# A change to a kernel

A Trainium2 kernel in raw Bass. Each change is traced through the code before it is run; then its result is given, and at the end why.

## The inputs

From the reference program:

~~~python
kernel_name = 'mk_perceiver_d2_seqx_r4_fcc7f2'
~~~

The reference program's inputs, by name, type and shape:

~~~text
x: float32 [32, 64, 256]
ctx_1024: float32 [32, 256, 256]
itok_BxS_0_511: int32 [32, 64]
fside_SxS2_0: float32 [64, 256]
L0_xattn_w_kv_comp: float32 [256, 64]
L0_xattn_w_q_down: float32 [256, 96]
L0_xattn_w_q_up: float32 [96, 1024]
L0_xattn_w_q_rope: float32 [96, 1024]
L0_xattn_w_k_up: float32 [64, 1024]
L0_xattn_w_k_rope: float32 [64, 64]
L0_xattn_w_v_up: float32 [64, 1024]
L0_xattn_w_out: float32 [1024, 256]
L0_attn_W_in: float32 [1024, 256]
L0_attn_conv_w: float32 [512, 4]
L0_attn_conv_b: float32 [512]
L0_attn_W_x: float32 [96, 512]
L0_attn_W_dt: float32 [512, 64]
L0_attn_b_dt: float32 [512]
L0_attn_A_log: float32 [512, 16]
L0_attn_Dp: float32 [512]
L0_attn_W_out: float32 [256, 512]
L0_ffn_gate_w: float32 [64, 256]
L0_ffn_gate_b: float32 [64]
L0_ffn_w1: float32 [64, 176, 256]
L0_ffn_w2: float32 [64, 256, 176]
L0_ffn_w3: float32 [64, 176, 256]
L0_ffn_ws1: float32 [352, 256]
L0_ffn_ws2: float32 [256, 352]
L0_ffn_ws3: float32 [352, 256]
L1_xattn_Wq: float32 [16, 256, 16]
L1_xattn_bq: float32 [16, 16]
L1_xattn_Wk: float32 [16, 256, 16]
L1_xattn_bk: float32 [16, 16]
L1_xattn_Wv: float32 [16, 256, 16]
L1_xattn_bv: float32 [16, 16]
L1_xattn_Wo: float32 [256, 256]
L1_xattn_bo: float32 [256]
L1_attn_Wq: float32 [256, 256]
L1_attn_Wk: float32 [256, 256]
L1_attn_Wv: float32 [256, 256]
L1_attn_Wo: float32 [256, 256]
L1_ffn_w_router: float32 [256, 64]
L1_ffn_b_router: float32 [64]
L1_ffn_we_gate: float32 [64, 256, 128]
L1_ffn_we_up: float32 [64, 256, 128]
L1_ffn_we_down: float32 [64, 128, 256]
L1_ffn_ws_gate: float32 [256, 128]
L1_ffn_ws_up: float32 [256, 128]
L1_ffn_ws_down: float32 [128, 256]
~~~

## The kernel

This version passes the check below. Parts that the changes do not touch are left out, as marked.

~~~python
from contextlib import ExitStack
import numpy as np
import concourse.bass as bass
from concourse import mybir
F32 = mybir.dt.float32
I32 = mybir.dt.int32
U32 = mybir.dt.uint32
BF16 = mybir.dt.bfloat16
F16 = mybir.dt.float16
ALU = mybir.AluOpType
ACT = mybir.ActivationFunctionType
AX_X = mybir.AxisListType.X
P = 128
B, S, D = 32, 64, 256
SK = 256
T = B * S
# ... lines 17 to 21 left out
HD, KVC, QC, RD = 64, 64, 96, 64
LOOK = 3
KROWS = B * SK
DI, NST, DTR, KC = 512, 16, 64, 4
NCH = DI // P
GT = 512
NG = T // GT
# ... lines 29 to 38 left out
class Stage:
    def __init__(self, nc, name):
        self.nc, self.name, self.ctx, self.sems = nc, name, ExitStack(), {}
    def sb(self, name, shape, dt=F32):
        return self.ctx.enter_context(self.nc.sbuf_tensor(f"{self.name}_{name}", shape, dt))
    def ps(self, name, shape):
        return self.ctx.enter_context(self.nc.psum_tensor(f"{self.name}_{name}", shape, F32))
    def sem(self, name, u=0):
        if (name, u) not in self.sems:
            self.sems[name, u] = self.nc.alloc_semaphore(f"{self.name}_{name}{u}")
        return self.sems[name, u]
def bc(ap, shape):
    return ap.broadcast_to(shape)
class RowStats:
# ... lines 53 to 59 left out
    def vector_stats(self, v):
        st, X = self.st, self.e["X"]
# ... lines 62 to 84 left out
class LayerNorm(RowStats):
# ... lines 86 to 91 left out
    def vector_tile(self, v, p, u):
        st, X, t = self.st, self.e["X"], 2 * p + u
# ... lines 94 to 111 left out
def pipelined(eng, front, back, n=NT // 2):
# ... lines 113 to 121 left out
def in_steps(eng, parts, n, R, order=None):
# ... lines 123 to 139 left out
def stage_mla(nc, e, d):
    st = Stage(nc, "a")
    sb, ps, sem = st.sb, st.ps, st.sem
    X, ident = e["X"], e["ident"]
# ... lines 144 to 149 left out
    with st.ctx:
# ... lines 151 to 160 left out
        rows = sb("rows", [P, 2, NT])
# ... lines 162 to 202 left out
        NXL = 4
        ctx_v = d["ctxT"].rearrange("(g b) p k n -> g p b k n", b=2)
        tab_v = table[0:KROWS, :].rearrange("(g j p) c -> g p j c", p=P, j=4)
        with nc.Block() as block:
            @block.sync
            def _(sp):
                for n in range(2):
                    for dst, src in LOADS[n]:
                        sp.dma_start(dst, src).then_inc(sem("weights", n), 16)
# ... lines 212 to 218 left out
                for dst, src in LOADS[2]:
                    sp.dma_start(dst, src).then_inc(sem("weights", 2), 16)
# ... lines 221 to 249 left out
            def _(a):
                for n in range(NXL):
                    lo, hi = n * NT // NXL, (n + 1) * NT // NXL
                    a.dma_start(X[:, lo:hi, :], d["x"].rearrange("(t p) d -> p t d", p=P)[:, lo:hi, :]).then_inc(sem("x", n), 16)
                a.dma_start(ident[:, :], d["ident"]).then_inc(sem("ident"), 16)
                a.wait_ge(sem("wk_prod"), 1)
                for k in range(KD):
                    a.activation(wk[:, k, KVC:W2], psk[:, 0, k * RD:(k + 1) * RD], ACT.Copy).then_inc(sem("wk_copied"), 1)
                a.wait_ge(sem("wq_prod"), 1)
                a.wait_ge(sem("weights", 1), W_ALL[1])
                for k in range(2):
                    a.activation(wq[:, 8 * k:8 * k + 8, 0:KVC], psk[0:QC, 2 + k, :].rearrange("p (h c) -> p h c", h=8),
                                 ACT.Copy).then_inc(sem("wq_copied"), 1)
                ln.scalar_std(a)
                with a.Fori(0, NT // 2) as p:
                    for u in range(2):
                        a.wait_ge(sem("keys_done", u), p + 1)
                        a.wait_ge(sem("tab_stored", u), 16 * p)
                        a.activation(tab[:, u, :, 0:KVC], psk[:, u, :].rearrange("p (j c) -> p j c", j=4)[:, :, 0:KVC],
                                     ACT.Copy).then_inc(sem("nope", u), 1)
                a.wait_ge(sem("mean_done"), 1)
                a.activation(mrow[:, :], psT[0:B, 0:W2], ACT.Copy, scale=1.0 / SK).then_inc(sem("mean_copied"), 1)
                a.wait_ge(sem("mean_copied"), 1)
                a.dma_start(table[KROWS:KROWS + B, :], mrow[:, :]).then_inc(sem("mean_stored"), 16)
                a.wait_ge(sem("mean_stored"), 16)
                a.wait_ge(sem("ident"), 16)
# ... lines 276 to 286 left out
            def _(v):
# ... lines 288 to 307 left out
                v.tensor_tensor(idx[:, :, :], idx[:, :, :], bc(rows[:, 0, None, :], [P, LOOK, NT]), ALU.add).then_inc(sem("seg"), 1)
                v.tensor_tensor(good[:, 0, :], good[:, 0, :], none[:, 0, :], ALU.add).then_inc(sem("seg"), 1)
                v.wait_ge(sem("seg"), 13)
                v.tensor_tensor(none[:, 1, :], rows[:, 1, :], idx[:, 0, :], ALU.subtract).then_inc(sem("seg"), 1)
# ... lines 312 to 319 left out
                with v.Fori(0, NT // 2) as p:
                    for u in range(2):
# ... lines 322 to 327 left out
                        v.tensor_tensor(ra[:, u, 1, :, 0:hf], kr[:, :, hf:RD], sink[:, :, 0:hf], ALU.mult).then_inc(sem("ra", u), 1)
                        v.tensor_tensor(ra[:, u, 1, :, hf:RD], kr[:, :, 0:hf], sink[:, :, hf:RD], ALU.mult).then_inc(sem("ra", u), 1)
                        v.wait_ge(sem("ra", u), 3 * p + 3)
                        v.tensor_tensor(tab[:, u, :, KVC:W2], ra[:, u, 0], ra[:, u, 1], ALU.add).then_inc(sem("rope", u), 1)
# ... lines 332 to 334 left out
        with nc.Block() as block:
# ... lines 336 to 341 left out
            def _(g):
# ... lines 343 to 350 left out
                def rope(t):
# ... lines 352 to 355 left out
                    g.tensor_tensor(kra[:, u, 0], kk, bc(cosq[:, None, :], [P, LOOK, RD]), ALU.mult).then_inc(sem("kra"), 1)
                    g.tensor_tensor(kra[:, u, 1, :, 0:hf], kk[:, :, hf:RD], bc(sinq[:, None, 0:hf], [P, LOOK, hf]), ALU.mult).then_inc(sem("kra"), 1)
                    g.tensor_tensor(kra[:, u, 1, :, hf:RD], kk[:, :, 0:hf], bc(sinq[:, None, hf:RD], [P, LOOK, hf]), ALU.mult).then_inc(sem("kra"), 1)
                    g.wait_ge(sem("kra"), 3 * t + 3)
                    g.tensor_tensor(kk, kra[:, u, 0], kra[:, u, 1], ALU.add).then_inc(sem("kr"), 1)
                def weighted(t):
# ... lines 362 to 365 left out
                    for j in range(LOOK):
                        g.tensor_tensor(ol[:, u, j], bc(probs[:, u, j, :, None], [P, H, KVC]),
                                        bc(kg[:, t % KR, j:j + 1, 0:KVC], [P, H, KVC]), ALU.mult).then_inc(sem("ol"), 1)
# ... lines 369 to 376 left out
            def _(pe):
                def wo_part(r):
                    if r:
                        pe.wait_ge(sem("wo_copied"), r)
                    for i in range(4):
                        h = 4 * r + i
                        lo = D * (i // 2)
# ... lines 384 to 446 left out
            def _(a):
                def wo_part(r):
                    a.wait_ge(sem("wo_prod"), r + 1)
                    a.activation(wo[:, 2 * r:2 * r + 2, :], psm[:, :].rearrange("p (n d) -> p n d", n=2), ACT.Copy).then_inc(sem("wo_copied"), 1)
                def normed(t):
                    if t >= 2:
                        a.wait_ge(sem("t_done"), t - 1)
                    a.activation(xs[:, t % 2, :], X[:, t, :], ACT.Identity, bias=ln.bias[:, t:t + 1], scale=ln.rstd[:, t:t + 1]).then_inc(sem("xs"), 1)
                def rows(t):
# ... lines 456 to 458 left out
                    a.activation(xts[:, t % 2].rearrange("p k n -> p (k n)"), psT[:, 0:D], ACT.Copy).then_inc(sem("xts"), 1)
                def down(t):
# ... lines 461 to 463 left out
                    a.activation(qc[:, t % 2, :], psT[0:QC, D:D + P], ACT.Copy, scale=SCALE).then_inc(sem("qc"), 1)
# ... lines 465 to 472 left out
                def exps(t):
                    a.wait_ge(sem("shifted"), t + 1)
                    w = e3[:, t % 2].rearrange("p a j h -> p (a j h)")
                    a.activation(w, w, ACT.Exp).then_inc(sem("exp"), 1)
                def turned(t, b):
# ... lines 478 to 480 left out
                    a.activation(oT[:, t % 2, 4 * b:4 * b + 4, :].rearrange("p n c -> p (n c)"), psm[:, :], ACT.Copy).then_inc(sem("oT", b), 1)
# ... lines 482 to 504 left out
            def _(v):
                def products(t, b):
# ... lines 507 to 513 left out
                    for j in range(LOOK):
                        v.tensor_tensor(prod[:, u, b, j], q, bc(kg[:, t % KR, j:j + 1, :], [P, HH, W2]), ALU.mult).then_inc(sem("prod"), 1)
                def sums(t, b):
# ... lines 517 to 519 left out
                    lo = 1 if b else 2
                    v.tensor_reduce(raw[:, t % 2, b, lo:LOOK, :], prod[:, t % 2, b, lo:LOOK], AX_X, ALU.add).then_inc(sem("red"), 1)
                def by_head(x):
                    return x.rearrange("p a j h -> p a h j")
                def shifted(t):
# ... lines 525 to 529 left out
                    v.tensor_tensor(s_p[:, u], raw[:, u], bc(seen_p[:, t, None, :, None], [P, 2, LOOK, HH]), ALU.add).then_inc(sem("seen"), 1)
# ... lines 531 to 533 left out
                    v.tensor_tensor(e3[:, u], s_p[:, u], bc(mx[:, u, 0, :, None, :], [P, 2, LOOK, HH]), ALU.subtract).then_inc(sem("shifted"), 1)
# ... lines 535 to 545 left out
                def added(t):
                    v.wait_ge(sem("y_done"), t + 1)
                    v.tensor_tensor(X[:, t, :], X[:, t, :], aux[:, 0:D], ALU.add).then_inc(sem("x_added"), 1)
                for t in STEPS:
# ... lines 550 to 558 left out
                        products(t, 1)
                    if tile(t - 3):
                        added(t - 3)
                    if tile(t):
                        sums(t, 1)
def stage_mamba(nc, e, d):
    st = Stage(nc, "b")
    sb, ps, sem = st.sb, st.ps, st.sem
    X, ident = e["X"], e["ident"]
# ... lines 568 to 574 stand in the diff
        convw, convb = sb("convw", [P, NCH, KC]), sb("convb", [P, NCH])
        cdiag = sb("cdiag", [P, NCH, KC, P])
        wx = sb("wx", [P, NCH, DTR + 2 * NST])
        wdt, bdt = sb("wdt", [DTR, DI]), sb("bdt", [P, NCH])
        A, Dp = sb("A", [P, NCH, NST]), sb("Dp", [P, NCH])
        wout = sb("wout", [P, NCH, D])
# ... lines 581 to 598 stand in the diff
                 (wx[:, :, :], d["b_wx"]), (wdt[:, :], d["b_wdt"]), (bdt[:, :], d["b_bdt"]),
# ... lines 600 to 612 stand in the diff
            first = [(at[r], n, r) for n, at in table.items() for r in range(len(at)) if at[r] < NU]
            return [(n, 0, r) for i, n, r in sorted(first, key=lambda f: f[0])]
        turn = {}
        for piece in ahead(PE_AT) + [q for u in range(NU * NG) for q in due(PE_AT, u // NU, u % NU)] + [("O", NG - 1, t) for t in range(4)]:
            turn[piece] = len(turn)
        def bank(name, g, r):
            return turn[name, g, r] % 2, turn[name, g, r] // 2
        def pe_takes(pe, name, g, r):
            s, k = bank(name, g, r)
            if k:
                pe.wait_ge(sem("psw_free", s), k)
            return s
        def reader_takes(eng, name, g, r):
            s, k = bank(name, g, r)
            eng.wait_ge(sem("psw_ready", s), k + 1)
            return s
        def taken(eng, name, g, r):
            s, k = bank(name, g, r)
            eng.wait_ge(sem("psw_free", s), k + 1)
        with nc.Block() as block:
            @block.sync
            def _(sp):
# ... lines 635 to 648 stand in the diff
                    if name == "T":
                        pe.wait_ge(sem("xs"), 4 * g + 2 * r + 2)
                        s = pe_takes(pe, name, g, r)
                        for j in range(2):
                            for k in range(KD):
                                mm = pe.transpose(psw[:, s, (2 * k + j) * P:(2 * k + j + 1) * P], xs[:, j, k * P:(k + 1) * P], ident[:, :])
                    elif name in "XZ":
                        for t in range(2):
                            taken(pe, "T", g, t)
                        pe.wait_ge(sem("weights"), W_ALL)
                        s, c = pe_takes(pe, name, g, r), r + NCH * (name == "Z")
                        for k in range(KD):
                            mm = pe.matmul(psw[:, s, :], win[:, k, c * P:(c + 1) * P], xnT[:, k, :], start=(k == 0), stop=(k == KD - 1))
                    elif name == "V":
                        taken(pe, "X", g, r)
                        pe.wait_ge(sem("pads"), 2)
# ... lines 665 to 671 stand in the diff
                        for c in range(NCH):
                            mm = pe.matmul(psw[0:DTR + 2 * NST, s, :], wx[:, c, :], xc[:, g % 2, c, :], start=(c == 0), stop=(c == NCH - 1))
                    elif name == "D":
# ... lines 675 to 703 stand in the diff
            def _(a):
                ln.scalar_std(a)
                a.wait_ge(sem("weights"), W_ALL)
                a.activation(A[:, :, :], A[:, :, :], ACT.Exp).then_inc(sem("A_exp"), 1)
                a.wait_ge(sem("ln_bias"), 1)
                a.wait_ge(sem("pads"), 2)
                def piece(name, g, r):
                    if name == "N":
                        t, n = 4 * g + r, 2 * g + r // 2 - 1
                        if n >= 0:
                            s, k = bank("T", n // 2, n % 2)
                            a.wait_ge(sem("psw_ready", s), k + 1)
                        a.activation(xs[:, r % 2, :], X[:, t, :], ACT.Identity, bias=ln.bias[:, t:t + 1], scale=ln.rstd[:, t:t + 1]
                                     ).then_inc(sem("xs"), 1)
                    elif name == "T":
                        s = reader_takes(a, name, g, r)
                        if g and r == 0:
                            zs, zk = bank("Z", g - 1, NCH - 1)
                            a.wait_ge(sem("psw_ready", zs), zk + 1)
                        a.activation(xnT[:, :, 2 * r * P:2 * (r + 1) * P], psw[:, s, :].rearrange("p (k n) -> p k n", k=KD), ACT.Copy
# ... lines 724 to 730 stand in the diff
                        if g >= 2:
                            a.wait_ge(sem("yz"), NCH * (g - 1))
                        a.activation(xc[:, g % 2, r, :], psw[:, s, :], ACT.Identity, bias=convb[:, r:r + 1]).then_inc(sem("psw_free", s), 1)
                    elif name == "S":
                        for c in range(NCH):
                            taken(a, "V", g, c)
                        a.activation(xc[:, g % 2], xc[:, g % 2], ACT.Silu).then_inc(sem("silu"), 1)
# ... lines 738 to 747 stand in the diff
                            a.wait_ge(sem("delta"), NCH * (g - 1) + r + 1)
                            a.wait_ge(sem("dx"), NCH * (g - 1) + r + 1)
                            a.wait_ge(sem("dA"), NU * (g - 1) + NQ * (r + 1))
                        a.activation(delta[:, r, :], psw[:, s, :], ACT.Relu, bias=bdt[:, r:r + 1])
                        if r == NCH - 1:
                            a.wait_ge(sem("delta"), NCH * g + 1)
                        a.activation(th[:, r % (NCH - 1), :], psw[:, s, :], ACT.Abs, bias=bdt[:, r:r + 1]).then_inc(sem("psw_free", s), 1)
                    elif name == "L":
                        tv = th[:, 0:1, :] if r == 0 else th[:, :, :]
                        for c in (0,) if r == 0 else (1, 2, 3):
                            taken(a, "D", g, c)
# ... lines 759 to 764 stand in the diff
                            a.wait_ge(sem("yz"), NCH * (g - 1) + r + 1)
                        a.activation(z[:, r, :], psw[:, s, :], ACT.Copy).then_inc(sem("psw_free", s), 1)
                    elif name == "G":
# ... lines 768 to 778 stand in the diff
                        a.wait_ge(sem("delta"), NCH * g + c + 1)
                        a.wait_ge(sem("A_neg"), 1)
                    if u >= DB:
                        a.wait_ge(sem("scan"), u - DB + 1)
# ... lines 783 to 822 stand in the diff
                ln.vector_stats(v)
                ln.vector_bias(v)
                v.wait_ge(sem("weights"), W_ALL)
# ... lines 826 to 854 stand in the diff
                    v.wait_ge(sem("gate"), g + 1)
                    v.scalar_tensor_tensor(psy[:, k % 2, :], xc[:, g % 2, c, :], Dp[:, c:c + 1], psy[:, k % 2, :], ALU.mult, ALU.add
                                           ).then_inc(sem("y"), 1)
                    v.wait_ge(sem("y"), k + 1)
                    if g and c == 0:
                        reader_takes(v, "O", g - 1, 3)
                    v.tensor_tensor(yz[:, c, :], z[:, c, :], psy[:, k % 2, :], ALU.mult).then_inc(sem("yz"), 1)
# ... lines 862 to 875 stand in the diff
                    added(NG - 1, t)
def stage_moe(nc, e, d, layer):
    st = Stage(nc, f"m{layer}")
    sb, ps, sem = st.sb, st.ps, st.sem
    X, ident = e["X"], e["ident"]
    capped = layer == 0
    K = K0 if capped else K1
    NB_ = E if capped else NB1
    NHB = 2 if capped else 1
    CW = [P, P, HB0 + I0B] if capped else [F1, F1]
    SI = SI0 if capped else F1
    SBW = [min(P, SI - P * n) for n in range(SB0 if capped else 1)]
    NSB = len(SBW)
    xn, y = d[f"xn{layer}"], d[f"y{layer}"]
    R = 8
    with st.ctx:
# ... lines 892 to 904 left out
        with r.ctx:
# ... lines 906 to 923 left out
            before = r.sb("before", [P, NT + 1, E])
# ... lines 925 to 942 left out
            with nc.Block() as block:
                @block.sync
                def _(sp):
                    for dst, src in LOADS:
                        sp.dma_start(dst, src).then_inc(rs("weights"), 16)
# ... lines 948 to 986 left out
                def _(a):
                    ln.scalar_std(a)
                    def rows(p, u):
                        a.wait_ge(rs("logits", u), p)
                        ln.scalar_tile(a, p, u, xnT[:, :, bass.ds(P * (2 * p + u), P)])
                        a.activation(xts[:, u], ln.banks[u][:, 0:D].rearrange("p (k n) -> p k n", k=KD), ACT.Copy).then_inc(rs("xts", u), 1)
                    def logits(p, u):
                        a.wait_ge(rs("logits", u), p + 1)
                        carry_waits(a, rs("passed_act"))
                        a.activation(sc[:, bass.ds(2 * p + u, 1), :].rearrange("p o e -> p (o e)"), psc[:, 8 * u, :], ACT.Copy).then_inc(rs("logits_out", u), 1)
                    in_steps(a, [rows, logits], NT // 2, 2)
                    if capped:
                        a.wait_ge(rs("shifted"), 1)
                        a.activation(ex[:, :, :], sc[:, :, :], ACT.Exp).then_inc(rs("exp"), 1)
                    else:
                        for u in range(2):
                            a.wait_ge(rs("logits_out", u), NT // 2)
                        a.activation(ex[:, :, :], sc[:, :, :], ACT.Exp, scale=-1.0).then_inc(rs("exp"), 1)
                @block.vector
                def _(v):
# ... lines 1007 to 1029 left out
                    if capped:
                        step(v.tensor_reduce(row[:, 0, :], sc[:, :, :], AX_X, ALU.max))
                        v.tensor_tensor(sc[:, :, :], sc[:, :, :], bc(row[:, 0, :, None], NE), ALU.subtract).then_inc(rs("shifted"), 1)
# ... lines 1033 to 1068 left out
                    for k in range(K):
                        v.tensor_tensor(oh[:, :, k, :], bc(iota[:, None, :], NE), bc(topf[:, :, k:k + 1], NE), ALU.is_equal).then_inc(rs("oh"), 1)
# ... lines 1071 to 1126 left out
        with x.ctx:
# ... lines 1128 to 1139 left out
            with nc.Block() as block:
# ... lines 1141 to 1157 left out
                def _(g):
                    def rows(b):
# ... lines 1160 to 1165 left out
                    def outputs(b):
                        j, n = b % R, b // R
                        g.wait_ge(xs("yb", b % 2), b // 2 + 1)
                        g.indirect_dma_start(out=y, out_offset=bass.IndirectOffsetOnAxis(ap=dest[:, b:b + 1], axis=0), in_=yb[:, j, :],
                                             in_offset=None, bounds_check=T * K - 1, oob_is_err=False).then_inc(xs("y_stored", j), 16)
# ... lines 1171 to 1180 left out
                def _(pe):
# ... lines 1182 to 1188 left out
                    def hidden(p, j):
# ... lines 1190 to 1193 left out
                        for n in range(len(CW)):
                            lo = sum(CW[:n])
# ... lines 1196 to 1213 left out
                def _(a):
                    def rows(p, j):
# ... lines 1216 to 1218 left out
                        a.activation(xe[:, u].rearrange("p k n -> p (k n)"), psx[u][:, 0:D], ACT.Copy).then_inc(xs("xe", u), 1)
# ... lines 1220 to 1227 left out
                    def store(p, j):
                        u = j % 2
                        a.wait_ge(xs("yb", u), used(p, j) + 1)
                        a.dma_start(y.rearrange("(b p) d -> b p d", p=P)[bass.ds(R * p + j, 1)].rearrange("o p d -> (o p) d"), yb[:, j, :]).then_inc(xs("y_stored", j), 16)
# ... lines 1232 to 1261 left out
        with c.ctx:
# ... lines 1263 to 1266 left out
            sgs, hs = c.sb("sgs", [P, 2, GT]), c.sb("hs", [P, 2, NSB, GT])
# ... lines 1268 to 1335 left out
                        v.tensor_tensor(hs[0:w, g % 2, n, :], sgs[0:w, m % 2, :], pgu[m % 2][0:w, 1, :], ALU.mult).then_inc(cs("hs"), 1)
# ... lines 1337 to 1371 left out
def stage_cross(nc, e, d):
    st = Stage(nc, "x")
    sb, ps, sem = st.sb, st.ps, st.sem
    X, ident = e["X"], e["ident"]
# ... lines 1376 to 1378 left out
    with st.ctx:
        wq, wk, wv, wo = (sb(n, [P, KD, D]) for n in ("wq", "wk", "wv", "wo"))
        bq, bk, bv = (sb(n, [P, F2]) for n in ("bq", "bk", "bv"))
        bo, one = sb("bo", [1, D]), sb("one", [1, P])
# ... lines 1383 to 1452 left out
        with nc.Block() as block:
# ... lines 1454 to 1461 left out
            def _(g):
# ... lines 1463 to 1469 left out
                def probs(b, h):
                    g.wait_ge(sem("rsum"), 2 * b + h + 1)
                    half = s[:, b % 2, 4 * h:4 * h + 4, :]
# ... lines 1473 to 1484 left out
            def _(pe):
# ... lines 1486 to 1518 left out
                def outputs(b):
# ... lines 1520 to 1523 left out
                        pe.wait_ge(sem("taken"), b)
                    if b // 2:
                        pe.wait_ge(sem("x_added"), b // 2)
                    for f in range(F2):
                        for t in range(2):
                            for r in range(NR):
                                lo = f * P + 32 * r
# ... lines 1531 to 1534 left out
                    pe.wait_ge(sem("taken"), 2 * p + 2)
# ... lines 1536 to 1608 left out
            def _(v):
                def scores(b, h):
# ... lines 1611 to 1617 left out
                    half = slice(4 * h, 4 * h + 4)
                    v.tensor_scalar(nm[:, b % 2, half], mx[:, b % 2, half], -ISC, None, ALU.mult).then_inc(sem("nm"), 1)
                def sums(b, h):
                    v.wait_ge(sem("exp"), 2 * b + h + 1)
                    half = slice(4 * h, 4 * h + 4)
# ... lines 1623 to 1628 left out
                def take(b):
# ... lines 1630 to 1633 left out
                    if b:
                        v.wait_ge(sem("taken"), b)
                    v.tensor_scalar(ov[:, :, :], po[:, :, 0, :], bm[:, 0:1], None, ALU.mult).then_inc(sem("first"), 1)
                    v.wait_ge(sem("first"), b + 1)
                    v.scalar_tensor_tensor(oT[:, p % 2, :, S * u:S * u + S], po[:, :, 1, :], bm[:, 1:2], ov[:, :, :], ALU.mult, ALU.add
                                           ).then_inc(sem("taken"), 1)
                def finish(p):
                    v.wait_ge(sem("y_done"), p + 1)
                    v.tensor_tensor(X[:, p, :], X[:, p, :], psO[:, D:2 * D], ALU.add).then_inc(sem("x_added"), 1)
# ... lines 1643 to 1664 left out
def stage_self(nc, e, d):
    st = Stage(nc, "s")
    sb, ps, sem = st.sb, st.ps, st.sem
    X, ident = e["X"], e["ident"]
# ... lines 1669 to 1671 left out
    with st.ctx:
# ... lines 1673 to 1699 left out
        with nc.Block() as block:
            @block.sync
            def _(sp):
                for dst, src in LOADS:
                    sp.dma_start(dst, src).then_inc(sem("weights"), 16)
                sp.wait_ge(sem("weights"), W_ALL)
            @block.gpsimd
            def _(g):
                g.wait_ge(sem("weights"), W_ALL)
                def queries(t):
# ... lines 1710 to 1716 left out
                    g.tensor_tensor(qblk[:, t % 2].rearrange("p f b h n -> p (f b) h n"), bc(qr[:, :].rearrange("p (o n) -> p o n", n=S)[:, :, None, :], [P, 4, 2, S]),
                                    bc(bm[:, None, :, None], [P, 4, 2, S]), ALU.mult).then_inc(sem("qblk"), 1)
# ... lines 1719 to 1723 left out
                def shifted(t):
                    g.wait_ge(sem("max"), t + 1)
                    g.tensor_tensor(heads(t), heads(t), bc(stat(t, 0), [P, 4 * NR, S]), ALU.subtract).then_inc(sem("shifted"), 1)
                def probs(t):
                    g.wait_ge(sem("rsum"), t + 1)
                    g.tensor_tensor(heads(t), heads(t), bc(stat(t, 2), [P, 4 * NR, S]), ALU.mult).then_inc(sem("probs"), 1)
# ... lines 1730 to 1746 left out
            def _(pe):
                pe.wait_ge(sem("weights"), W_ALL)
                def rows(t):
# ... lines 1750 to 1800 left out
                def outputs(t):
# ... lines 1802 to 1804 left out
                    if t:
                        pe.wait_ge(sem("taken"), t)
                    for b in range(2):
                        for f in range(F2):
                            for r in range(NR):
                                lo = f * P + 32 * r
# ... lines 1811 to 1813 left out
                def project(t):
                    pe.wait_ge(sem("taken"), t + 1)
# ... lines 1816 to 1846 left out
            def _(a):
# ... lines 1848 to 1850 left out
                def normed(t):
                    if t >= 2:
                        a.wait_ge(sem("t_done"), t - 1)
                    a.activation(xs[:, t % 2, :], X[:, t, :], ACT.Identity, bias=ln.bias[:, t:t + 1], scale=ln.rstd[:, t:t + 1]).then_inc(sem("xs"), 1)
                def rows(t):
# ... lines 1856 to 1858 left out
                    a.activation(xnT[:, t % 2].rearrange("p k n -> p (k n)"), psQ[:, D:2 * D], ACT.Copy).then_inc(sem("xnT"), 1)
# ... lines 1860 to 1868 left out
                def exps(t):
                    a.wait_ge(sem("shifted"), t + 1)
                    a.activation(heads(t), heads(t), ACT.Exp, scale=ISC).then_inc(sem("exp"), 1)
                def turned(t, h):
# ... lines 1873 to 1875 left out
                    a.activation(pT[:, t % 2, 4 * h:4 * h + 4].rearrange("p h n -> p (h n)"), psP[:, h, :], ACT.Copy).then_inc(sem("pT", h), 1)
# ... lines 1877 to 1898 left out
            def _(v):
# ... lines 1900 to 1902 left out
                def rope(t, n, done, out):
# ... lines 1904 to 1907 left out
                    v.tensor_tensor(ra[:, n].rearrange("p m (o x) -> p m o x", x=S), psQ[:, :].rearrange("p (m o x) -> p m o x", m=2, x=S),
                                    bc(turns[:, :, None, :], shape), ALU.mult).then_inc(sem("rq" if n == 0 else "rk"), 1)
# ... lines 1910 to 1913 left out
                def masked(t):
# ... lines 1915 to 1917 left out
                    v.tensor_tensor(s[:, t % SB].rearrange("p r f b k -> p r (f b) k"), psS[:, :, 0:4 * S].rearrange("p r (o k) -> p r o k", k=S),
                                    bc(causal[:, None, None, :], [P, NR, 4, S]), ALU.add).then_inc(sem("masked"), 1)
# ... lines 1920 to 1926 left out
                def take(t):
# ... lines 1928 to 1930 left out
                    if t:
                        v.wait_ge(sem("taken"), t)
# ... lines 1933 to 1937 left out
                    ins.then_inc(sem("taken"), 1)
                def added(t):
                    v.wait_ge(sem("y_done"), t + 1)
                    v.tensor_tensor(X[:, t, :], X[:, t, :], psQ[:, 0:D], ALU.add).then_inc(sem("x_added"), 1)
# ... lines 1942 to 1961 left out
def build(nc, d, out, stages):
    ctx = ExitStack()
    with ctx:
        X = ctx.enter_context(nc.sbuf_tensor("X", [P, NT, D], F32))
        ident = ctx.enter_context(nc.sbuf_tensor("ident", [P, P], F32))
# ... lines 1967 to 1971 left out
def rope_tables(pos, dim, base=10000.0):
    half = dim // 2
# ... lines 1974 to 1977 left out
def layout(i):
# ... lines 1979 to 1993 left out
    f["wqd"] = c(i["L0_xattn_w_q_down"].reshape(KD, P, QC).transpose(1, 0, 2))
    f["qrope"] = c(i["L0_xattn_w_q_rope"].reshape(QC, H, RD))
    ck, sk = rope_tables(np.arange(SK), RD)
    f["cosk"] = c(np.tile(ck.reshape(2, P, RD), (2, 1, 1)).transpose(1, 0, 2))
    f["sink"] = c(np.tile(sk.reshape(2, P, RD), (2, 1, 1)).transpose(1, 0, 2))
    cq, sq = rope_tables(np.arange(P) % S, RD)
    f["cosq"], f["sinq"] = cq, -sq
    b = np.arange(T).reshape(NT, P).T // S
    f["rows"] = c(np.stack([b * SK, KROWS + b], 1).astype(np.float32))
# ... lines 2003 to 2009 stand in the diff
    f["b_dp"] = c(i["L0_attn_Dp"].reshape(NCH, P).T)
    f["b_wout"] = c(i["L0_attn_W_out"].T.reshape(NCH, P, D).transpose(1, 0, 2))
    f["iota_e"] = np.arange(E, dtype=np.float32)
    f["iota_n"] = np.arange(NB1, dtype=np.float32)
    f["slot_base"] = np.arange(E, dtype=np.float32) * CAP0
    f["iota_b"] = c(np.arange(2 * P, dtype=np.float32).reshape(2, P).T)
    f["tokid"] = c(np.arange(T, dtype=np.int32).reshape(NT, P).T)
    f["ltri"] = np.triu(np.ones((P, P), np.float32), 1)
# ... lines 2018 to 2043 left out
    f["pair_mask"] = (np.arange(P)[:, None] // HK % 2 == np.arange(2)).astype(np.float32)
    f["half_mask"] = (np.arange(P)[:, None] // S == np.arange(2)).astype(np.float32)
    swap = np.arange(D).reshape(H, 2, HK // 2)[:, ::-1].reshape(D)
    for n in "qk":
        w = i[f"L1_attn_W{n}"]
        f[f"s_w{n}"], f[f"s_w{n}s"] = c(by_row(w.T)), c(by_row(w[swap].T))
    f["s_wv"], f["s_wo"] = c(by_row(i["L1_attn_Wv"].T)), c(by_row(i["L1_attn_Wo"].T))
    cs, sn = rope_tables(np.arange(S), HK)
    f["s_cos"], f["s_sin"] = c(np.tile(cs.T, (P // HK, 1))), c(np.tile(sn.T, (P // HK, 1)))
# ... lines 2053 to 2059 stand in the diff
    import concourse.bacc as bacc
    from concourse.bass_utils import run_bass_kernel_spmd
    nc = bacc.Bacc("TRN2", target_bir_lowering=False, num_devices=1)
    arrays = layout({k: np.asarray(v) for k, v in inputs.items()})
    d = {n: nc.dram_tensor(f"in_{n}", a.shape, mybir.dt.from_np(a.dtype), kind="ExternalInput").ap()
         for n, a in arrays.items()}
    for n, (shape, dt) in SCRATCH.items():
        d[n] = nc.dram_tensor(f"scratch_{n}", shape, dt).ap()
    out = nc.dram_tensor("out_x", [T, D], F32, kind="ExternalOutput").ap()
# ... lines 2069 to 2071 left out
~~~

## The check

Each version is built for the chip and then run in the instruction-level simulator with its race detector on. The run must end, and the outputs must be finite and agree with the reference within bounds. A version can fail by a data race, a semaphore race, a deadlock, NaN or inf, wrong values, a read of memory that it has not written, or a refusal by the build. The simulator fills memory that was never written with NaN and refuses most reads of bytes that still belong to an earlier tile.

## Change 1, to the kernel above

~~~diff
--- before.py
+++ after.py
@@ -568,7 +568,7 @@
     NB, CQ = GT // S, 2
     NQ = NST // CQ
     NU = NQ * NCH
-    HB, DB = 6, 4
+    HB, DB = 5, 4
     LP = S + KC - 1
     with st.ctx:
         win = sb("win", [P, KD, 2 * DI])
@@ -581,18 +581,21 @@
         ln = RowStats(st, e)
         xs = sb("xs", [P, 2, D])
         xnT = sb("xnT", [P, KD, GT])
-        xcp = sb("xcp", [P, NCH, NB, LP])
+        xcp = sb("xcp", [P, 2, NB, LP])
         xc = sb("xc", [P, 2, NCH, GT])
         z = sb("z", [P, NCH, GT])
         th = sb("th", [P, NCH - 1, GT])
         delta = sb("delta", [P, NCH, GT])
         dbc = sb("dbc", [DTR + 2 * NST, GT])
-        bcb = sb("bcb", [P, 2, NST, GT])
-        dA = sb("dA", [P, DB, CQ, GT])
-        h = sb("h", [P, HB, CQ, GT])
+        ccb = sb("ccb", [P, NQ, CQ * GT])
+        dA = sb("dA", [P, DB, NB, CQ, S])
+        h = sb("h", [P, HB, NB, CQ, S])
         yz = sb("yz", [P, NCH, GT])
-        pdx = ps("pdx", [P, 2, GT])
-        pbx = ps("pbx", [P, CQ, GT])
+        dx = sb("dx", [P, GT])
+        dxT = sb("dxT", [P, 2, NB // 2, P])
+        id2 = sb("id2", [P, S])
+        diag = sb("diag", [P, 2, NB // 2, NST, S])
+        pbx = ps("pbx", [P, 2, CQ * GT])
         psy = ps("psy", [P, 2, GT])
         psw = ps("psw", [P, 2, GT])
         LOADS = [(win[:, :, :], d["b_win"]), (convw[:, :, :], d["b_convw"]), (convb[:, :], d["b_convb"]),
@@ -600,13 +603,15 @@
                  (A[:, :, :], d["b_alog"]), (Dp[:, :], d["b_dp"]), (wout[:, :, :], d["b_wout"])]
         W_ALL = 16 * len(LOADS)
         rows = d["bc_rows"]
-        PE_AT = {"Z": (32, 33, 34, 35), "T": (4, 7), "O": (69, 70, 72, 73), "X": (10, 11, 13, 15), "V": (12, 14, 16, 18),
-                 "B": (22,), "D": (25, 28, 29, 30)}
-        ACT_AT = {"N": (6, 6, 9, 9), "T": (9, 12), "X": (15, 16, 18, 20), "V": (17, 19, 21, 23), "S": (24,), "B": (27,),
-                  "D": (30, 33, 34, 35), "L": (30, 36), "Z": (37, 38, 39, 40), "G": (41,)}
-        POOL_AT = {"A": (28, 35, 36, 37)}
-        DVE_AT = {"O": (71, 72, 74, 75)}
-        YZ, PDX = 2, 3
+        PE_AT = {"T": (4, 6), "X": (8, 9, 11, 13), "V": (10, 12, 14, 16), "B": (20,), "R": (22,), "D": (23, 26, 28, 30),
+                 "F": (29, 36, 44, 52), "Z": (15, 27, 31, 35), "O": (69, 70, 72, 73)}
+        ACT_AT = {"N": (4, 4, 8, 8), "T": (8, 10), "X": (12, 13, 15, 17), "V": (14, 16, 18, 20), "S": (21,), "B": (24,),
+                  "D": (27, 30, 32, 34), "L": (27, 35), "F": (33, 40, 48, 56), "Z": (19, 31, 35, 39), "G": (40,)}
+        POOL_AT = {"A": (26, 34, 35, 36), "M": (26, 35, 42, 50)}
+        DVE_AT = {"R": (23, 23, 24, 24), "O": (70, 71, 73, 74)}
+        YZ = 3
+        def by_half(x, b):
+            return x.rearrange("p (r b l) -> p b r l", r=2, l=S)[:, b]
         def due(table, g, i):
             return [(n, q, r) for n, at in table.items() for q in range(NG) for r in range(len(at)) if NU * (q - 1) + at[r] == NU * g + i]
         def ahead(table):
@@ -635,14 +640,11 @@
                 for dst, src in LOADS:
                     sp.dma_start(dst, src).then_inc(sem("weights"), 16)
                 for g in range(NG):
-                    sp.wait_ge(sem("rows_stored"), 16 * (g + 1))
+                    sp.wait_ge(sem("rows_stored"), 16 * CQ * (g + 1))
                     for nq in range(NQ):
                         if g:
                             sp.wait_ge(sem("hc"), NU * g - NQ + nq + 1)
-                        for k in range(2):
-                            src = rows[g:g + 1, k * NST + CQ * nq:k * NST + CQ * nq + CQ, :].rearrange("o n t -> (o n t)")
-                            sp.dma_start(bcb[:, k, CQ * nq:CQ * nq + CQ].rearrange("p n t -> p (n t)"), src.partition_broadcast(P)
-                                         ).then_inc(sem("bcast", nq), 16)
+                        sp.dma_start(ccb[:, nq, :], rows[g:g + 1, nq, :].rearrange("o t -> (o t)").partition_broadcast(P)).then_inc(sem("bcast", nq), 16)
             @block.tensor
             def _(pe):
                 def piece(name, g, r):
@@ -665,7 +667,7 @@
                         pe.wait_ge(sem("cdiag"), NCH * KC)
                         s = pe_takes(pe, name, g, r)
                         for k in range(KC):
-                            mm = pe.matmul(psw[:, s, :], cdiag[:, r, k, :], xcp[:, r, :, k:k + S], start=(k == 0), stop=(k == KC - 1))
+                            mm = pe.matmul(psw[:, s, :], cdiag[:, r, k, :], xcp[:, r % 2, :, k:k + S], start=(k == 0), stop=(k == KC - 1))
                     elif name == "B":
                         pe.wait_ge(sem("silu"), g + 1)
                         s = pe_takes(pe, name, g, r)
@@ -675,29 +677,60 @@
                         taken(pe, "B", g, 0)
                         s = pe_takes(pe, name, g, r)
                         mm = pe.matmul(psw[:, s, :], wdt[:, r * P:(r + 1) * P], dbc[0:DTR, :], start=True, stop=True)
+                    elif name == "R":
+                        taken(pe, "B", g, 0)
+                        s = pe_takes(pe, name, g, r)
+                        for b in range(NB // 2):
+                            mm = pe.transpose(psw[:, s, 2 * NST * b:2 * NST * (b + 1)], by_half(dbc[DTR:DTR + 2 * NST, :], b), ident[DTR:DTR + 2 * NST, DTR:DTR + 2 * NST])
+                    elif name == "F":
+                        k = NCH * g + r
+                        pe.wait_ge(sem("dx"), k + 1)
+                        s = pe_takes(pe, name, g, r)
+                        for b in range(NB // 2):
+                            mm = pe.transpose(psw[:, s, P * b:P * (b + 1)], by_half(dx[:, :], b), ident[:, :])
                     elif name == "O":
                         pe.wait_ge(sem("yz"), NCH * (g + 1))
                         s = pe_takes(pe, name, g, r)
                         for c in range(NCH):
                             mm = pe.matmul(psw[:, s, 0:D], yz[:, c, r * P:(r + 1) * P], wout[:, c, :], start=(c == 0), stop=(c == NCH - 1))
                     mm.then_inc(sem("psw_ready", s), 1)
-                def summed(g, i):
-                    u, c, nq = NU * g + i, i // NQ, i % NQ
+                def spread(u):
+                    g, k, nq = u // NU, u // NQ, u % NQ
+                    taken(pe, "F", g, k % NCH)
+                    taken(pe, "R", g, 0)
+                    if u >= 2:
+                        pe.wait_ge(sem("scan"), u - 1)
+                    for b in range(NB // 2):
+                        for r in range(2):
+                            half, lo = slice(S * r, S * r + S), GT * r + P * b
+                            mm = pe.matmul(pbx[:, u % 2, lo:lo + P], dxT[half, k % 2, b, :], diag[half, g % 2, b, CQ * nq:CQ * nq + CQ, :].rearrange("p n l -> p (n l)"),
+                                           start=True, stop=True)
+                    mm.then_inc(sem("bx"), 1)
+                def summed(u):
+                    g, i = u // NU, u % NU
+                    c, nq = i // NQ, i % NQ
                     k = NCH * g + c
                     if nq == 0 and k >= 2:
                         pe.wait_ge(sem("yz"), k - 1)
                     pe.wait_ge(sem("hc"), u + 1)
                     for j in range(CQ):
-                        mm = pe.matmul(psy[:, k % 2, :], ident[:, :], h[:, u % HB, j, :], start=(nq == 0 and j == 0),
+                        mm = pe.matmul(psy[:, k % 2, :], ident[:, :], h[:, u % HB, :, j, :], start=(nq == 0 and j == 0),
                                        stop=(nq == NQ - 1 and j == CQ - 1))
                     mm.then_inc(sem("h_free"), 1)
                 for n, q, r in ahead(PE_AT):
                     piece(n, q, r)
+                spread(0)
                 for g in range(NG):
                     for i in range(NU):
+                        u = NU * g + i
+                        if u + 1 < NU * NG:
+                            spread(u + 1)
+                        if u >= 2:
+                            summed(u - 2)
                         for n, q, r in due(PE_AT, g, i):
                             piece(n, q, r)
-                        summed(g, i)
+                for u in range(NU * NG - 2, NU * NG):
+                    summed(u)
                 for t in range(4):
                     piece("O", NG - 1, t)
             @block.scalar
@@ -724,7 +757,9 @@
                                      ).then_inc(sem("psw_free", s), 1)
                     elif name == "X":
                         s = reader_takes(a, name, g, r)
-                        a.activation(xcp[:, r, :, KC - 1:LP], psw[:, s, :].rearrange("p (b l) -> p b l", b=NB), ACT.Copy
+                        if g or r >= 2:
+                            reader_takes(a, "V", g - (r < 2), (r + 2) % NCH)
+                        a.activation(xcp[:, r % 2, :, KC - 1:LP], psw[:, s, :].rearrange("p (b l) -> p b l", b=NB), ACT.Copy
                                      ).then_inc(sem("psw_free", s), 1)
                     elif name == "V":
                         s = reader_takes(a, name, g, r)
@@ -738,10 +773,13 @@
                     elif name == "B":
                         s = reader_takes(a, name, g, r)
                         if g:
-                            a.wait_ge(sem("rows_stored"), 16 * g)
+                            a.wait_ge(sem("rows_stored"), 16 * CQ * g)
                         a.activation(dbc[:, :], psw[0:DTR + 2 * NST, s, :], ACT.Copy).then_inc(sem("psw_free", s), 1)
                         taken(a, "B", g, 0)
-                        a.dma_start(rows[g:g + 1].rearrange("o n t -> (o n) t"), dbc[DTR:DTR + 2 * NST, :]).then_inc(sem("rows_stored"), 16)
+                        for j in range(CQ):
+                            lo = DTR + NST + NQ * j
+                            a.dma_start(rows[g].rearrange("n (b j l) -> n j b l", b=NB, j=CQ)[:, j], dbc[lo:lo + NQ, :].rearrange("n (b l) -> n b l", b=NB)
+                                        ).then_inc(sem("rows_stored"), 16)
                     elif name == "D":
                         s = reader_takes(a, name, g, r)
                         if g:
@@ -759,6 +797,12 @@
                         a.activation(tv, tv, ACT.Exp, scale=-1.0).then_inc(sem("sp_exp"), 1)
                         a.wait_ge(sem("sp_exp"), 2 * g + r + 1)
                         a.activation(tv, tv, ACT.Ln, bias=1.0).then_inc(sem("sp_ln"), 1)
+                    elif name == "F":
+                        k = NCH * g + r
+                        s = reader_takes(a, name, g, r)
+                        if k >= 2:
+                            a.wait_ge(sem("bx"), NQ * (k - 1))
+                        a.activation(dxT[:, k % 2].rearrange("p b n -> p (b n)"), psw[:, s, :], ACT.Copy).then_inc(sem("psw_free", s), 1)
                     elif name == "Z":
                         s = reader_takes(a, name, g, r)
                         if g:
@@ -768,11 +812,6 @@
                         for c in range(NCH):
                             taken(a, "Z", g, c)
                         a.activation(z[:, :, :], z[:, :, :], ACT.Silu).then_inc(sem("gate"), 1)
-                def inputs(k):
-                    a.wait_ge(sem("silu"), k // NCH + 1)
-                    if k >= 2:
-                        a.wait_ge(sem("scan"), NQ * (k - 1))
-                    a.activation(pdx[:, k % 2, :], xc[:, k // NCH % 2, k % NCH, :], ACT.Copy).then_inc(sem("pdx"), 1)
                 def decay(g, i):
                     u, c, nq = NU * g + i, i // NQ, i % NQ
                     if nq == 0:
@@ -783,40 +822,49 @@
                     dv = delta[:, c, :].rearrange("p (b l) -> p b l", b=NB)[:, :, 1:S]
                     for j in range(CQ):
                         n = CQ * nq + j
-                        ins = a.activation(dA[:, u % DB, j, :].rearrange("p (b l) -> p b l", b=NB)[:, :, 1:S], dv, ACT.Exp,
+                        ins = a.activation(dA[:, u % DB, :, j, 1:S], dv, ACT.Exp,
                                            scale=A[:, c, n:n + 1])
                     ins.then_inc(sem("dA"), 1)
                 for n, q, r in ahead(ACT_AT):
                     piece(n, q, r)
-                inputs(0)
                 for g in range(NG):
                     for i in range(NU):
-                        if i % NQ == PDX and NCH * g + i // NQ + 1 < NCH * NG:
-                            inputs(NCH * g + i // NQ + 1)
                         for n, q, r in due(ACT_AT, g, i):
                             piece(n, q, r)
                         decay(g, i)
-                a.wait_ge(sem("rows_stored"), 16 * NG)
+                a.wait_ge(sem("rows_stored"), 16 * CQ * NG)
             @block.gpsimd
             def _(q):
-                q.memset(dA[:, :, :, :], 0.0).then_inc(sem("pads"), 1)
+                q.memset(dA[:, :, :, :, :], 0.0).then_inc(sem("pads"), 1)
                 q.memset(xcp[:, :, :, 0:KC - 1], 0.0).then_inc(sem("pads"), 1)
                 def softplus(g, c):
                     q.wait_ge(sem("sp_ln"), 2 * g + min(c, 1) + 1)
                     q.tensor_tensor(delta[:, c, :], delta[:, c, :], th[:, c % (NCH - 1), :], ALU.add).then_inc(sem("delta"), 1)
+                def inputs(g, c):
+                    k = NCH * g + c
+                    q.wait_ge(sem("delta"), k + 1)
+                    q.wait_ge(sem("silu"), g + 1)
+                    if k:
+                        reader_takes(q, "F", (k - 1) // NCH, (k - 1) % NCH)
+                    q.tensor_tensor(dx[:, :], delta[:, c, :], xc[:, g % 2, c, :], ALU.mult).then_inc(sem("dx"), 1)
+                def piece(name, g, c):
+                    if name == "A":
+                        softplus(g, c)
+                    else:
+                        inputs(g, c)
                 def weighted(g, i):
                     u, nq = NU * g + i, i % NQ
-                    hs = h[:, u % HB]
+                    hs = h[:, u % HB].rearrange("p b j l -> p (b j l)")
                     q.wait_ge(sem("scan"), u + 1)
                     if i < NQ:
-                        q.wait_ge(sem("bcast", nq), 32 * (g + 1))
-                    q.tensor_tensor(hs, hs, bcb[:, 1, CQ * nq:CQ * nq + CQ], ALU.mult).then_inc(sem("hc"), 1)
+                        q.wait_ge(sem("bcast", nq), 16 * (g + 1))
+                    q.tensor_tensor(hs, hs, ccb[:, nq, :], ALU.mult).then_inc(sem("hc"), 1)
                 for n, w, c in ahead(POOL_AT):
-                    softplus(w, c)
+                    piece(n, w, c)
                 for g in range(NG):
                     for i in range(NU):
                         for n, w, c in due(POOL_AT, g, i):
-                            softplus(w, c)
+                            piece(n, w, c)
                         weighted(g, i)
             @block.vector
             def _(v):
@@ -826,29 +874,24 @@
                 for c in range(NCH):
                     for k in range(KC):
                         v.tensor_scalar(cdiag[:, c, k, :], ident[:, :], convw[:, c, k:k + 1], None, ALU.mult).then_inc(sem("cdiag"), 1)
+                v.tensor_tensor(id2[:, :], ident[:, 0:S], ident[:, S:P], ALU.add)
                 v.wait_ge(sem("A_exp"), 1)
                 v.tensor_scalar(A[:, :, :], A[:, :, :], -1.0, None, ALU.mult).then_inc(sem("A_neg"), 1)
                 v.wait_ge(sem("pads"), 2)
-                def begin(k):
-                    g, c = k // NCH, k % NCH
-                    v.wait_ge(sem("pdx"), k + 1)
-                    v.wait_ge(sem("delta"), k + 1)
-                    v.tensor_tensor(pdx[:, k % 2, :], delta[:, c, :], pdx[:, k % 2, :], ALU.mult).then_inc(sem("dx"), 1)
-                    v.wait_ge(sem("dx"), k + 1)
+                def spread(g, b):
+                    s = reader_takes(v, "R", g, 0)
+                    ins = v.tensor_tensor(diag[:, g % 2, b], bc(id2[:, None, :], [P, NST, S]),
+                                          bc(psw[:, s, 2 * NST * b:2 * NST * b + NST, None], [P, NST, S]), ALU.mult)
+                    if b == NB // 2 - 1:
+                        ins.then_inc(sem("psw_free", s), 1)
                 def scanned(g, i):
-                    u, c, nq = NU * g + i, i // NQ, i % NQ
-                    if c == 0:
-                        v.wait_ge(sem("bcast", nq), 32 * (g + 1))
-                    if u:
-                        v.wait_ge(sem("scan"), u)
-                    v.tensor_tensor(pbx[:, :, :], bc(pdx[:, (NCH * g + c) % 2, None, :], [P, CQ, GT]), bcb[:, 0, CQ * nq:CQ * nq + CQ],
-                                    ALU.mult).then_inc(sem("bx"), 1)
+                    u = NU * g + i
                     v.wait_ge(sem("bx"), u + 1)
                     v.wait_ge(sem("dA"), u + 1)
                     if u >= HB:
                         v.wait_ge(sem("h_free"), u - HB + 1)
-                    v.tensor_tensor_scan(h[:, u % HB].rearrange("p j n -> p (j n)"), dA[:, u % DB].rearrange("p j n -> p (j n)"),
-                                         pbx[:, :, :].rearrange("p j n -> p (j n)"), 0.0, ALU.mult, ALU.add).then_inc(sem("scan"), 1)
+                    v.tensor_tensor_scan(h[:, u % HB].rearrange("p b j l -> p (b j l)"), dA[:, u % DB].rearrange("p b j l -> p (b j l)"),
+                                         pbx[:, u % 2, :], 0.0, ALU.mult, ALU.add).then_inc(sem("scan"), 1)
                 def gated(k):
                     g, c = k // NCH, k % NCH
                     v.wait_ge(sem("h_free"), NQ * (k + 1))
@@ -862,14 +905,19 @@
                 def added(g, t):
                     s = reader_takes(v, "O", g, t)
                     v.tensor_tensor(X[:, 4 * g + t, :], X[:, 4 * g + t, :], psw[:, s, 0:D], ALU.add).then_inc(sem("psw_free", s), 1)
+                def piece(name, g, r):
+                    if name == "R":
+                        spread(g, r)
+                    else:
+                        added(g, r)
+                for n, q, r in ahead(DVE_AT):
+                    piece(n, q, r)
                 for g in range(NG):
                     for i in range(NU):
-                        if i % NQ == 0:
-                            begin(NCH * g + i // NQ)
                         if i % NQ == YZ and NCH * g + i // NQ:
                             gated(NCH * g + i // NQ - 1)
-                        for n, q, t in due(DVE_AT, g, i):
-                            added(q, t)
+                        for n, q, r in due(DVE_AT, g, i):
+                            piece(n, q, r)
                         scanned(g, i)
                 gated(NCH * NG - 1)
                 for t in range(4):
@@ -2003,7 +2051,8 @@
     f["b_win"] = c(i["L0_attn_W_in"].T.reshape(KD, P, 2 * DI).transpose(1, 0, 2))
     f["b_convw"] = c(i["L0_attn_conv_w"].reshape(NCH, P, KC).transpose(1, 0, 2))
     f["b_convb"] = c(i["L0_attn_conv_b"].reshape(NCH, P).T)
-    f["b_wx"] = c(i["L0_attn_W_x"].T.reshape(NCH, P, DTR + 2 * NST).transpose(1, 0, 2))
+    order = np.concatenate([np.arange(DTR + NST), DTR + NST + np.arange(NST).reshape(-1, 2).T.reshape(-1)])
+    f["b_wx"] = c(i["L0_attn_W_x"][order].T.reshape(NCH, P, DTR + 2 * NST).transpose(1, 0, 2))
     f["b_wdt"] = c(i["L0_attn_W_dt"].T)
     f["b_bdt"] = c(i["L0_attn_b_dt"].reshape(NCH, P).T)
     f["b_alog"] = c(i["L0_attn_A_log"].reshape(NCH, P, NST).transpose(1, 0, 2))
@@ -2053,7 +2102,7 @@
     f["s_causal"] = np.where(np.arange(S)[None, :] > np.arange(P)[:, None] % S, NEG, 0.0).astype(np.float32)
     return f
 STAGES = [stage_mla, stage_mamba, stage_moe0, stage_cross, stage_self, stage_moe1]
-SCRATCH = {"key_table": ([KROWS + B, KVC + RD], F32), "bc_rows": ([NG, 2 * NST, GT], F32),
+SCRATCH = {"key_table": ([KROWS + B, KVC + RD], F32), "bc_rows": ([NG, NST // 2, 2 * GT], F32),
            "xn0": ([T, D], F32), "xn1": ([T, D], F32),
            "y0": ([T * K0, D], F32), "y1": ([SLOTS1, D], F32)}
 def kernel(**inputs):
~~~

### Trace

1. Hunks, in order.
- `HB` goes from 6 to 5, and `xcp` shrinks to two chunk slots.
- `bcb` and `pdx` go; `ccb`, `dx`, `dxT`, `id2` and `diag` come. `dA` and `h` become batch-major, and `pbx` becomes [P, 2, 1024].
- The piece tables gain "R", "F" and "M"; the `psw` turns change with them.
- The sync engine broadcasts only C rows, with counts 16·CQ and 16.
- PE gains R and F transposes and `spread`; `summed` lags by two units.
- ACT: X waits on V, B stores in two DMAs, F copies to `dxT`, and `inputs` goes.
- Pool gains `inputs`, writing `dx`.
- DVE writes `id2`, builds `diag`, and only scans. `begin` and the `pbx` multiply go.
- The host reorders the C rows of `b_wx`, and `bc_rows` changes shape.

2. Space. `bcb` frees 65536 bytes per partition, `h` 4096 and `xcp` 4288. Added are `ccb` 32768, `dx` 2048, `dxT` 4096, `id2` 256 and `diag` 32768. The SBUF sum falls. PSUM: `pbx` is 4 banks, `psy` 2 and `psw` 2, eight as before. Space closes.

3. Do `pbx` matmuls collide? For r=0, partitions 0–63 feed `lo` = 0..384, bank 2(u%2). For r=1, partitions 64–127 feed `lo` = 512..896, the next bank. The Trainium skill's PSUM page forbids different row tiles in one bank at once; here each row tile has its own. Every matmul is a complete group in its own columns, so clearing the bits loses no sum. Reuse: unit u waits `scan` >= u-1, meaning units 0..u-2 are scanned. Closed.

4. Layout. `by_half` turns 512 tokens into (r,b,l), and half b transposes to partition 64r+l for batch 4r+b. `diag` row 64r+l holds B on the diagonal for each n, so the product lands at column 512r+128b+64j+l = 128(4r+b)+64j+l. That is the `(b j l)` order of `h` and `dA`. The `dA` column l=0 stays zero from the memset, so scans restart at each batch. R uses partitions 64–95 for both `dbc` and its identity block. Values close.

5. C rows. The host order puts even n first, then odd. The j=0 store takes `dbc` rows 80..87 and j=1 takes 88..95; row nq of `rows[g]` then holds n=2nq and 2nq+1 interleaved per batch. Two DMAs of 16 give 32 per group, and `16 * CQ * (g + 1)` is 32, 64, 96, 128. Each wait is for the full total outstanding. Each broadcast adds 16 on its `nq` semaphore; the next is held by `hc` of the last group. Closed.

6. `psw` turns before the loop: T0=0, T1=1, X0=2, X1=3, V0=4, X2=5, V1=6, X3=7, V2=8, Z0=9, V3=10, B=11, R=12, D0=13, D1=14, Z1=15, D2=16, F0=17, D3=18, Z2=19. D1 on bank 0 needs R freed, which DVE's four ahead spreads do. F0 on bank 1 needs Z1 freed by ACT at 31, which is ahead. Its `dx` needs A0 on Pool, fed by L0 at ACT 27. D3 needs D2 freed at ACT 32, loop unit 0. Z2 needs F0 freed at ACT 33, unit 1; `decay(0,0)` before it needs `delta` 1 and `A_neg` 1, both available. No cycle here.

7. Middle trip, k=1. PE at iteration 7 issues `spread(8)`, which waits for ACT's F1 at unit 8. ACT reaches that after `decay` of unit 7, which waits `scan` >= 4. Units 0–7 already have `bx`, so DVE proceeds. `scanned(7)` waits `h_free` >= 3, and PE has issued `summed` for units 0–4 by iteration 6. Closed. The end drains units 126 and 127 before the last O pieces.

8. Reuse of the small buffers. `xcp` slot r%2 is rewritten after `psw_ready` of the V two chunks back: X2 waits V0, X3 waits V1, and X0 of g=1 waits V2 of g=0. `dx` rewrite waits `psw_ready` of the previous F. `dxT` rewrite for k=2 waits `bx` >= 8, all units of k=0. `diag[g%2]` is rebuilt from unit 32(g-1)+23, after DVE itself has waited `bx` for every unit of group g-2. These close.

9. Who orders the bytes of `id2`? The writer is `v.tensor_tensor(id2[:, :], ident[:, 0:S], ident[:, S:P], ALU.add)`, with no increment. The reader is `v.tensor_tensor(diag[:, g % 2, b], bc(id2[:, None, :], ...)` on the same DVE. Between them stand `wait A_exp`, the negation of `A` with `A_neg`, `wait pads`, and the R `psw_ready` wait. The Vector engine page of the Trainium skill states that DRAIN does not make a same-engine read-after-write safe; a semaphore does, and one intervening DVE op was measured to remove the stale read in its case. That measurement is not a recorded order.

10. Could another engine carry the order back? A completion of `id2` or a later DVE op would have to be seen before the first spread. `A_exp` and `pads` come from ACT and Pool and depend on no later DVE op. R for g=0 needs B taken, which needs silu and the V pieces; V waits `cdiag` >= 16, whose last increment precedes `id2`. `A_neg` is waited on only in ACT's `decay`, after all of ACT's ahead pieces, and B is among those ahead pieces. So neither `id2` nor `A_neg` lies upstream of R at g=0. All four g=0 spreads (23, 23, 24, 24) are ahead pieces and run before DVE's first scan, so `bx` does not help either. The edge is missing.

11. Does this program elsewhere rely on DVE order alone for such a read? Printed chains wait explicitly: `v.wait_ge(sem("y"), k + 1)` before reading `psy`, `v.wait_ge(sem("ra", u), 3 * p + 3)`, and the removed `v.wait_ge(sem("dx"), k + 1)`. That suggests the race check asks for a wait. The first three R reads of `psw` also lack increments, but the fourth follows them in the strict FIFO and releases the bank, so that release is different in kind: its later increment is waited on.

12. Weighing. Layout, counts, banks and the traced turns hold. The one open access is the `id2` read in the first `diag` build, unordered on every schedule and met before any scan. The intervening `A` op might keep the bytes right, so wrong values are unlikely. The forecast is a data race reported on `id2`.

Verdict before the run: it fails with a data race (chance of passing: 12 in 100).

### Result

The version was refused by the build.

~~~text
AssertionError: matmul: the stationary operand (lhsT) lowers to [[512, 32], [256, 2], [1, 64]], which must be a [K, M] pattern with exactly one free dimension (got 3 dims including the partition dim); slice or rearrange lhsT so its free dims merge (the compiler back end: "RHS AP can only have one free dimension")
  line 2019, in build: s(nc, e, d)
  line 648, in stage_mamba: @block.tensor
  line 721, in _: piece(n, q, r)
  line 684, in piece: mm = pe.transpose(psw[:, s, 2 * NST * b:2 * NST * (b + 1)], by_half(dbc[DTR:DTR + 2 * NST, :], b), ident[DTR:DTR + 2 * NST, DTR:DTR + 2 * NST])
~~~

## Trying a fix

The build refuses a transpose whose stationary operand has two free dimensions. In piece "R", `by_half(dbc[...], b)` keeps r and l apart: l steps 1 for 64 elements, r steps 256 (four batches of `S`) for 2, over 32 partitions of pitch 512. These cannot merge. Piece "F" makes the same slip with `by_half(dx[:, :], b)`. A repair must put batch 4r+b on output partitions 64r to 64r+63 from single-run operands. Two 64-column transposes per b supply that; permuting `dbc` would disturb "D" and the stores. `by_half` then has no user. Trace steps 9 and 10 also show `id2` written without an increment before `diag` reads it; that read gets a wait.

~~~diff
--- before.py
+++ after.py
@@ -611,6 +611,4 @@
         DVE_AT = {"R": (23, 23, 24, 24), "O": (70, 71, 73, 74)}
         YZ = 3
-        def by_half(x, b):
-            return x.rearrange("p (r b l) -> p b r l", r=2, l=S)[:, b]
         def due(table, g, i):
             return [(n, q, r) for n, at in table.items() for q in range(NG) for r in range(len(at)) if NU * (q - 1) + at[r] == NU * g + i]
@@ -682,5 +680,8 @@
                         s = pe_takes(pe, name, g, r)
                         for b in range(NB // 2):
-                            mm = pe.transpose(psw[:, s, 2 * NST * b:2 * NST * (b + 1)], by_half(dbc[DTR:DTR + 2 * NST, :], b), ident[DTR:DTR + 2 * NST, DTR:DTR + 2 * NST])
+                            for i in range(2):
+                                lo = S * (NB // 2 * i + b)
+                                mm = pe.transpose(psw[S * i:S * i + S, s, 2 * NST * b:2 * NST * (b + 1)], dbc[DTR:DTR + 2 * NST, lo:lo + S],
+                                                  ident[DTR:DTR + 2 * NST, DTR:DTR + 2 * NST])
                     elif name == "F":
                         k = NCH * g + r
@@ -688,5 +689,7 @@
                         s = pe_takes(pe, name, g, r)
                         for b in range(NB // 2):
-                            mm = pe.transpose(psw[:, s, P * b:P * (b + 1)], by_half(dx[:, :], b), ident[:, :])
+                            for i in range(2):
+                                lo = S * (NB // 2 * i + b)
+                                mm = pe.transpose(psw[S * i:S * i + S, s, P * b:P * (b + 1)], dx[:, lo:lo + S], ident[:, :])
                     elif name == "O":
                         pe.wait_ge(sem("yz"), NCH * (g + 1))
@@ -875,5 +878,6 @@
                     for k in range(KC):
                         v.tensor_scalar(cdiag[:, c, k, :], ident[:, :], convw[:, c, k:k + 1], None, ALU.mult).then_inc(sem("cdiag"), 1)
-                v.tensor_tensor(id2[:, :], ident[:, 0:S], ident[:, S:P], ALU.add)
+                v.tensor_tensor(id2[:, :], ident[:, 0:S], ident[:, S:P], ALU.add).then_inc(sem("id2"), 1)
+                v.wait_ge(sem("id2"), 1)
                 v.wait_ge(sem("A_exp"), 1)
                 v.tensor_scalar(A[:, :, :], A[:, :, :], -1.0, None, ALU.mult).then_inc(sem("A_neg"), 1)
~~~

Each stationary operand is now one run of 64 columns, and each output fills 64 partitions starting at 0 or 64, so `diag` and `dxT` receive the same layout. Both halves of a bank come from one row tile and different column tiles, and the last transpose still carries the single increment, so counts hold. The `id2` wait adds one semaphore and cannot block. The remaining risks are a refusal of the 32-row, 64-column tile position and a race the build error hid. Chance of passing: 72 in 100.

The patched version was refused by the build.

~~~text
DOES NOT COMPILE: (Matmult: I-3108)Source Kernel "kernel:"File "kernel.py",line 684 [INTERNAL_ERROR] [NCC_IBIR151] PSUM partition on transpose matrix multiplication outputs must be 0, got partition 64 instead!
[cut]
~~~

### A second try, on top of the first

The run shows the first cause was right and its patch fell short: the operand of three dimensions is no longer complained of, but the cure placed the second half where a transpose may not write. The message, cut at its end, gives NCC_IBIR151: a transpose output must start at PSUM partition 0, and line 684 gave 64. That is `psw[S * i:S * i + S, ...]` in piece "R" at i=1, where `S` is 64; piece "F" has the same output. A repair must keep the second half on partitions 64 to 127 without transpose mode. A plain matmul against the identity computes in.T @ identity, the same values, and its output may start at partition 64 as a column tile. Both pieces change; each product is one complete group.

~~~diff
--- before.py
+++ after.py
@@ -682,6 +682,6 @@
                             for i in range(2):
                                 lo = S * (NB // 2 * i + b)
-                                mm = pe.transpose(psw[S * i:S * i + S, s, 2 * NST * b:2 * NST * (b + 1)], dbc[DTR:DTR + 2 * NST, lo:lo + S],
-                                                  ident[DTR:DTR + 2 * NST, DTR:DTR + 2 * NST])
+                                mm = pe.matmul(psw[S * i:S * i + S, s, 2 * NST * b:2 * NST * (b + 1)], dbc[DTR:DTR + 2 * NST, lo:lo + S],
+                                               ident[DTR:DTR + 2 * NST, DTR:DTR + 2 * NST], start=True, stop=True)
                     elif name == "F":
                         k = NCH * g + r
@@ -691,5 +691,5 @@
                             for i in range(2):
                                 lo = S * (NB // 2 * i + b)
-                                mm = pe.transpose(psw[S * i:S * i + S, s, P * b:P * (b + 1)], dx[:, lo:lo + S], ident[:, :])
+                                mm = pe.matmul(psw[S * i:S * i + S, s, P * b:P * (b + 1)], dx[:, lo:lo + S], ident[:, :], start=True, stop=True)
                     elif name == "O":
                         pe.wait_ge(sem("yz"), NCH * (g + 1))
~~~

The refused rule concerns transposes, and none now writes above partition 0. The Trainium skill's TensorEngine page lets a matmul output start at partition 64. Each start clears written-bits only in its own quadrants and leaves data alone, and no sum spans two products, so earlier columns survive. Operands, columns and increments stay the same. The products round like the existing identity matmuls in `summed`. Remaining risks are the 32-row by 64-column tile and a race not yet exposed. Chance of passing: 76 in 100.

The patched version passed the check.

The run confirms that both pieces build with 64-column identity matmuls and that values and order hold; the patched version was not run on a chip. It cures the fault and gives up transpose mode, with eight matmuls per piece for four. The second try's "must" is too strong: with `dx` and rows 64 to 79 of `dbc` written in (b, r, l) order, one run of 128 columns could feed each transpose with its output at partition 0. "D" reads rows 0 to 63 and the stores read rows 80 to 95, so neither would change. No run tested the `id2` wait alone.

## Why change 1 failed

One rule refused change 1, by its message: a stationary operand needs exactly one free dimension, and the `by_half` view in piece "R" has two. A second rule, that a float32 transpose such as these must start its output at PSUM partition 0, refused only the first patch; change 1 wrote its transposes from partition 0. A plain matmul may start at 64, by the TensorEngine page of the Trainium skill. Before the change, "T" kept both rules with contiguous slices `xs[:, j, k * P:(k + 1) * P]` and output `psw[:, s, ...]`. Views such as `xcp[:, r, :, k:k + S]` were moving operands.

On a chip. The build refuses this version, so no program exists and nothing reaches a chip.

The trace in hindsight. Step 4 went wrong. It followed `by_half` as an index map and ended "Values close". It assumed that any view with the right elements could feed a transpose, and never wrote the operand as [step, count] pairs. The contiguous slices of piece "T" marked the new operand's form as the thing to question. Step 3 likewise tested banks but no operand shapes, though `dxT[half, k % 2, b, :]` happens to have one free dimension.

Steps 9 to 12 named the missing order on `id2`. The refusal of change 1 came before the race check, so whether it would have reported that read is not shown. The patched version adds `.then_inc(sem("id2"), 1)` and `v.wait_ge(sem("id2"), 1)`, so it does not have that gap. Step 12 went wrong in calling the `id2` read the one open access and in forecasting a race: the transposes of "R" and "F" were open too, and a build refusal is met before any race.

The recounted sizes, turns and semaphore values in steps 2, 5, 6 and 7 hold.

To carry over. When a change gives a matmul or transpose a new stationary operand or output, write the stationary operand as [step, count] pairs and confirm that its free dimensions merge into one, and that a float32 transpose's output starts at partition 0, before tracing values or order.
